# Reworked start of the scan phase: split input loads, first-chunk normalisation on the Vector engine, projection-weight preparation shared with the Scalar engine

A Trainium2 kernel in raw Bass, reviewed for correctness before it was run.

## The reference

~~~python
import numpy as np
import jax
import jax.numpy as jnp
def _softmax(x, axis=-1):
    return jax.nn.softmax(x, axis=axis)
def _gelu(x):
    return jax.nn.gelu(x, approximate=True)
def _silu(x):
    return jax.nn.silu(x)
def _sigmoid(x):
    return jax.nn.sigmoid(x)
def _layernorm(x, axis=-1, eps=1e-05):
    m = jnp.mean(x, axis=axis, keepdims=True)
    v = jnp.var(x, axis=axis, keepdims=True)
    return (x - m) / jnp.sqrt(v + eps)
def _scatter_add(tgt, idx, src, axis=0):
    return tgt.at[idx].add(src)
def _segment_sum(src, seg, n):
    return jax.ops.segment_sum(src, seg, n)
kernel_name = 'mk_seq_preln_d1_jaxref_r4_bfeaa9'
def setup_inputs(seed: int=0):
    np.random.seed(seed)
    _w = jnp.asarray
    def _L0_attn_setup():
        import jax, jax.numpy as jnp
        import numpy as np
        from jax import lax
        DIM = 256
        B, N = (4, 1024)
        def _rmsnorm(x, gamma):
            scale = jnp.asarray(x.shape[-1], x.dtype) ** 0.5
            norm = jnp.sqrt(jnp.sum(x * x, axis=-1, keepdims=True))
            return x / jnp.maximum(norm, 1e-12) * scale * gamma
        key = jax.random.key(seed)
        k1, k2 = jax.random.split(key)
        x = jax.random.normal(k1, (B, N, DIM), dtype=jnp.float32)
        w_qkva = jax.random.normal(k2, (3 * DIM, DIM), dtype=jnp.float32) * DIM ** (-0.5)
        gamma = jnp.ones((DIM,), dtype=jnp.float32)
        return {'x': x, 'w_qkva': w_qkva, 'gamma': gamma}
    _L0_attn_in = _L0_attn_setup()
    def _L0_ffn_setup():
        import jax, jax.numpy as jnp
        import numpy as np
        D_MODEL = 256
        HIDDEN = 1024
        NUM_ROUTED = 7
        TOP_K = 2
        def _swiglu(x_flat, wg, wu, wd):
            g = jnp.einsum('nd,edh->enh', x_flat, wg)
            u = jnp.einsum('nd,edh->enh', x_flat, wu)
            h = jax.nn.silu(g) * u
            return jnp.einsum('enh,ehd->end', h, wd)
        key = jax.random.key(seed)
        ks = jax.random.split(key, 8)
        s = 0.02
        return {'x': jax.random.normal(ks[0], (4, 512, D_MODEL), jnp.float32), 'router_w': jax.random.normal(ks[1], (NUM_ROUTED, D_MODEL), jnp.float32) * s, 'w_gate': jax.random.normal(ks[2], (NUM_ROUTED, D_MODEL, HIDDEN), jnp.float32) * s, 'w_up': jax.random.normal(ks[3], (NUM_ROUTED, D_MODEL, HIDDEN), jnp.float32) * s, 'w_down': jax.random.normal(ks[4], (NUM_ROUTED, HIDDEN, D_MODEL), jnp.float32) * s, 'sw_gate': jax.random.normal(ks[5], (1, D_MODEL, HIDDEN), jnp.float32) * s, 'sw_up': jax.random.normal(ks[6], (1, D_MODEL, HIDDEN), jnp.float32) * s, 'sw_down': jax.random.normal(ks[7], (1, HIDDEN, D_MODEL), jnp.float32) * s}
    _L0_ffn_in = _L0_ffn_setup()
    _d = {'L0_attn_x': _L0_attn_in['x'], 'L0_attn_w_qkva': _L0_attn_in['w_qkva'], 'L0_attn_gamma': _L0_attn_in['gamma'], 'L0_ffn_router_w': _L0_ffn_in['router_w'], 'L0_ffn_w_gate': _L0_ffn_in['w_gate'], 'L0_ffn_w_up': _L0_ffn_in['w_up'], 'L0_ffn_w_down': _L0_ffn_in['w_down'], 'L0_ffn_sw_gate': _L0_ffn_in['sw_gate'], 'L0_ffn_sw_up': _L0_ffn_in['sw_up'], 'L0_ffn_sw_down': _L0_ffn_in['sw_down']}
    _x0 = _d['L0_attn_x']
    _d['L0_attn_x'] = jax.random.normal(jax.random.fold_in(jax.random.key(seed), 1), (4, 1024, 256), dtype=_x0.dtype)
    del _x0
    return _d
def reference(L0_attn_x, L0_attn_w_qkva, L0_attn_gamma, L0_ffn_router_w, L0_ffn_w_gate, L0_ffn_w_up, L0_ffn_w_down, L0_ffn_sw_gate, L0_ffn_sw_up, L0_ffn_sw_down):
    def _L0_attn_ref(x, w_qkva, gamma):
        import jax, jax.numpy as jnp
        import numpy as np
        from jax import lax
        DIM = 256
        B, N = (4, 1024)
        def _rmsnorm(x, gamma):
            scale = jnp.asarray(x.shape[-1], x.dtype) ** 0.5
            norm = jnp.sqrt(jnp.sum(x * x, axis=-1, keepdims=True))
            return x / jnp.maximum(norm, 1e-12) * scale * gamma
        h = _rmsnorm(x, gamma)
        qkva = jnp.einsum('bnd,ed->bne', h, w_qkva)
        q, kv, a = jnp.split(qkva, 3, axis=-1)
        a = jax.nn.sigmoid(a)
        def binary_operator(e_i, e_j):
            a_i, kv_i = e_i
            a_j, kv_j = e_j
            return (a_j * a_i, a_j * kv_i + kv_j)
        _, y = lax.associative_scan(binary_operator, (a, kv), axis=1)
        return q * y
    def _L0_ffn_ref(x, router_w, w_gate, w_up, w_down, sw_gate, sw_up, sw_down):
        import jax, jax.numpy as jnp
        import numpy as np
        D_MODEL = 256
        HIDDEN = 1024
        NUM_ROUTED = 7
        TOP_K = 2
        def _swiglu(x_flat, wg, wu, wd):
            g = jnp.einsum('nd,edh->enh', x_flat, wg)
            u = jnp.einsum('nd,edh->enh', x_flat, wu)
            h = jax.nn.silu(g) * u
            return jnp.einsum('enh,ehd->end', h, wd)
        orig_shape = x.shape
        x_flat = x.reshape(-1, orig_shape[-1])
        N = x_flat.shape[0]
        logits = x_flat @ router_w.T
        top_vals, top_idx = jax.lax.top_k(logits, TOP_K)
        top_w = jax.nn.softmax(top_vals, axis=-1)
        combine = jnp.sum(jax.nn.one_hot(top_idx, NUM_ROUTED, dtype=x.dtype) * top_w[..., None], axis=1)
        routed_out = _swiglu(x_flat, w_gate, w_up, w_down)
        mixed = jnp.einsum('end,ne->nd', routed_out, combine)
        shared_out = _swiglu(x_flat, sw_gate, sw_up, sw_down)
        mixed = mixed + jnp.mean(shared_out, axis=0)
        return mixed.reshape(orig_shape)
    x = L0_attn_x
    x = x + _L0_attn_ref(_layernorm(x, axis=-1), L0_attn_w_qkva, L0_attn_gamma)
    x = x + _L0_ffn_ref(_layernorm(x, axis=-1), L0_ffn_router_w, L0_ffn_w_gate, L0_ffn_w_up, L0_ffn_w_down, L0_ffn_sw_gate, L0_ffn_sw_up, L0_ffn_sw_down)
    return x
_drawn_inputs = setup_inputs
def setup_inputs(seed=0):
    import zlib
    import numpy as np
    out = dict(_drawn_inputs(seed))
    spreads = {'L0_attn_gamma': (1.0, 0.2)}
    factors = {'L0_ffn_router_w': 4.691,
     'L0_ffn_w_gate': 3.991,
     'L0_ffn_w_up': 3.944,
     'L0_ffn_w_down': 3.948,
     'L0_ffn_sw_gate': 2.85,
     'L0_ffn_sw_up': 2.817,
     'L0_ffn_sw_down': 2.818}
    for name, (base, spread) in spreads.items():
        noise = np.random.default_rng([zlib.crc32(name.encode()), seed]).standard_normal(out[name].shape)
        drawn = base * np.exp(spread * noise) if base else spread * noise
        out[name] = jnp.asarray(drawn.astype(out[name].dtype))
    for name, factor in factors.items():
        out[name] = (out[name] * factor).astype(out[name].dtype)
    return out
~~~

## The kernel before

This version passed the check below.

Parts that the change does not touch are left out, as marked.

~~~python
from contextlib import ExitStack
import concourse.bass as bass
from concourse import mybir
F32 = mybir.dt.float32
F32R = mybir.dt.float32r
I32 = mybir.dt.int32
ALU = mybir.AluOpType
ACT = mybir.ActivationFunctionType
AX_X = mybir.AxisListType.X
P = 128
SLOT = 256
EPS = 1e-5
TINY2 = 1e-24
LOWEST = -3.0e38
def preln_scan_moe_kernel(nc, x, w_qkva, gamma, router_w, w_gate, w_up, w_down,
                          sw_gate, sw_up, sw_down, out):
    B, S, D = x.shape
    E, _, H = w_gate.shape
    N = B * S
    TILES = N // P
    CH = 512
    CT = CH // P
    NC = N // CH
    KD = D // P
    JH = H // P
    EP = 8
    TOP = 2
    ST = SLOT // P
    SHARED = N // SLOT
    SA = SHARED // 2
    SBN = SHARED - SA
    BLOCKS = (TOP * N + E * (P - 1)) // P
    NS = E - 1
    ROUTED = (BLOCKS - NS + 1) // 2
    FULL = ROUTED * SLOT
    THR = N // P
    COLS = NS + ROUTED * ST
    assert NS % 2 == 0 and ROUTED % 2 == 0 and COLS >= BLOCKS and (BLOCKS - E) // 2 < ROUTED
    GT = 8
    CHUNKS = TOP * TILES // GT
    PAIRS = JH // 2
    WPART = KD * H
# ... lines 43 to 45 left out
    z_dram = nc.dram_tensor("z_rows", [N, D], F32).ap()
    sorted_dram = nc.dram_tensor("sorted_rows", [COLS * P, D], F32).ap()
    y_dram = nc.dram_tensor("expert_rows", [TOP * N + COLS * P, D], F32).ap()
    BK = 32
    NBK = P // BK
    LD = 16 * NBK
# ... lines 52 to 57 left out
    with ExitStack() as ctx:
# ... lines 59 to 125 left out
        GR = 8
# ... lines 127 to 139 left out
        warmed = sb("warmed", [P, 1])
        stats1 = sb("stats1", [P, CT, 6])
        stats2 = sb("stats2", [P, CT, 6])
        mv1 = sb("mv1", [P, TILES, 2])
        mv2 = sb("mv2", [P, TILES, 2])
        var1 = sb("var1", [P, TILES])
        scale1 = sb("scale1", [P, TILES])
        bias1 = sb("bias1", [P, TILES])
        scale2 = sb("scale2", [P, TILES])
        bias2 = sb("bias2", [P, TILES])
        p_var, p_len = (sb(n, [P, CT]) for n in ("p_var", "p_len"))
        state = sb("state", [P, KD])
        iota_i = sb("iota_i", [P, 64], I32)
        iota_f = sb("iota_f", [P, 64])
        DESC, SLOTS = iota_f[:, 0:EP], iota_f[0:1, EP:EP + ROUTED]
        assert EP + ROUTED <= 48
        logits = sb("logits", [P, TILES, EP])
        first = sb("first", [P, TOP, TILES, EP])
        tmp = sb("tmp", [P, TILES, EP])
        count = sb("count", [P, EP, TILES])
# ... lines 160 to 169 left out
        idx_x = sb("idx_x", [P, COLS], I32)
        idx_y = sb("idx_y", [P, COLS], I32)
        owner_f = sb("owner_f", [1, NS + ROUTED])
        owner = sb("owner", [1, NS + ROUTED], I32)
        assert base[0] <= nc.sbuf_usable_end, base[0]
        ps = ctx.enter_context(nc.psum_tensor("ps", [P, 8, 512], F32))
        def sem(name):
            return ctx.enter_context(nc.semaphore(name))
        x_in = [sem(f"x_in{g}") for g in range(NC)]
        small_in = sem("small_in")
        raw_in = [sem(f"raw_in{k}") for k in range(3)]
        lone_in = [sem(f"lone_in{i}") for i in range(NS)]
        first_in = [sem("first_in0"), sem("first_in1")]
        consts = sem("consts")
        pool_step = sem("pool_step")
        dve_step = sem("dve_step")
        prep = sem("prep")
        prep_done = sem("prep_done")
        wT_made = sem("wT_made")
        wT_rounded = sem("wT_rounded")
        wT_split = sem("wT_split")
        mv1_taken = sem("mv1_taken")
        mv1_ready, mv2_ready = sem("mv1_ready"), sem("mv2_ready")
        scaled1 = sem("scaled1")
        h_ready1 = sem("h_ready1")
        hT_psum = sem("hT_psum")
        hT_rounded = sem("hT_rounded")
        hT_split = sem("hT_split")
        a_psum, kv_psum, q_psum = sem("a_psum"), sem("kv_psum"), sem("q_psum")
        a_ready = sem("a_ready")
        y_ready = sem("y_ready")
# ... lines 201 to 235 left out
        down_free = sem("down_free")
        half_added = sem("half_added")
        y_half = sem("y_half")
        y_out = [sem("y_out0"), sem("y_out1")]
        got_in = [sem(f"got_in{k}") for k in range(GR)]
        mixed = sem("mixed")
        outs = sem("outs")
        PARTS = (2, 1, 0)
        PART_BANKS = (0, 1, 6)
        WARM = 18
        R0 = SA + NS
        NB0 = R0 + ROUTED
        def blocks_of(i):
            return 1 if i < NS else ST
        def col_of(i):
            return i if i < NS else NS + (i - NS) * ST
        def signals(i):
            return 16 * sum(blocks_of(k) for k in range(i % 2, i + 1, 2))
        LISTED = 2 + CHUNKS // 2
        assert LISTED == SA - 2
        def place_of(j, p):
            return j * ST + (p % ST + p // ST * (TILES // 2))
        def h32_of(par, early):
            return h32_early[:, par, :, :] if early else ps[:, 7, :].rearrange("p (j n) -> p j n", j=2)
        block = ctx.enter_context(nc.Block())
        def raw_rows(gate, up, down):
            return (gate.rearrange("(p k) h -> p k h", p=P), up.rearrange("(p k) h -> p k h", p=P),
                    down.rearrange("(j p) d -> p j d", p=P))
        raw_v = [raw[:, 0, :].rearrange("p (k h) -> p k h", k=KD),
                 raw[:, 1, :].rearrange("p (k h) -> p k h", k=KD),
                 raw[:, 2, :].rearrange("p (j d) -> p j d", j=JH)]
        def parts_of(w):
            return [w[:, 0, :].rearrange("p (k h) -> p k h", k=KD),
                    w[:, 1, :].rearrange("p (k h) -> p k h", k=KD),
                    w[:, 2, :].rearrange("p (j d) -> p j d", j=JH)]
        @block.sync
        def _(sp):
            for g in range(NC):
                sp.dma_start(resid[:, g * CT:(g + 1) * CT, :], x_t[:, g * CT:(g + 1) * CT, :]
                             ).then_inc(x_in[g], 16)
                if g == 0:
                    sp.wait_ge(small_in, 48)
            def load_x(n, slot, dram, par):
                sp.wait_ge(xT_psum, n + 1)
                for a in range(NBK):
                    sp.dma_start(x_rows[a * BK:(a + 1) * BK, par, :, :], piece_of(dram, slot, SLOT, a)
                                 ).then_inc(x_ld[par], 16)
            for k, src in enumerate(raw_rows(sw_gate[0], sw_up[0], sw_down[0])):
                sp.dma_start(raw_v[k], src).then_inc(raw_in[k], 16)
            z_v = z_dram.rearrange("(g k p) d -> g p k d", p=P, k=CT)
            def store_z(g):
                sp.wait_ge(z_ready, g + 1)
                sp.dma_start(z_v[g], z_all[:, g * CT:(g + 1) * CT, :]).then_inc(z_out[g], 16)
            for g in range(NC - 1):
                store_z(g)
# ... lines 291 to 305 left out
            def rows_of_expert(i):
                e = sp.value_load(owner[0:1, bass.ds(i, 1)], min_val=0, max_val=E - 1)
                def of(w):
                    return w[bass.ds(e, 1)].rearrange("a r c -> (a r) c")
                return raw_rows(of(w_gate), of(w_up), of(w_down))
            def load_expert(r, m):
                load_w(rows_of_expert(r + NS), m)
            def load_all(i, dst, signal):
                sources = rows_of_expert(i)
                for k in (1, 0, 2):
                    sp.dma_start(parts_of(dst)[k], sources[k]).then_inc(signal, 16)
            def put_x(i):
                sp.wait_ge(gath[i % 2], signals(i))
# ... lines 319 to 323 left out
            def load_sorted(i):
                sp.wait_ge(x_put[i % 2], 16 * (i // 2 + 1))
                for a in range(NBK):
# ... lines 327 to 329 left out
                    else:
                        sp.dma_start(x_rows[a * BK:(a + 1) * BK, i % 2, :, :],
                                     piece_of(sorted_dram, i - NS + NS // ST, SLOT, a)).then_inc(x_ld[i % 2], 16)
            def put_pair(r, par, nth):
                sp.wait_ge(gath[par], nth)
                sp.dma_start(rows_of(sorted_dram, r + NS // ST), x_stage[:, par, :, :]).then_inc(x_put[par], 16)
            def load_pair(r, par, nth):
                sp.wait_ge(x_put[par], nth)
                for a in range(NBK):
                    sp.dma_start(x_rows[a * BK:(a + 1) * BK, par, :, :],
# ... lines 340 to 410 left out
        def _(pool):
# ... lines 412 to 415 left out
            def step(ins):
                own(ins)
                pool.wait_ge(pool_step, made[0])
            own(pool.memset(ident[:, :], 0.0))
            own(pool.memset(below[:, :], 1.0))
            own(pool.memset(ones[:, :], 1.0))
            own(pool.memset(eps[:, :], EPS))
            own(pool.memset(power[:, :], -0.5))
            own(pool.iota(iota_i[:, 0:EP], pattern=[[-1, EP]], base=EP, channel_multiplier=0))
            own(pool.iota(iota_i[:, EP:48], pattern=[[1, 48 - EP]], base=0, channel_multiplier=0))
# ... lines 426 to 428 left out
            pool.wait_ge(pool_step, made[0])
            pool.affine_select(out=ident[:, :], in_=ident[:, :], compare_op=ALU.not_equal, fill=1.0,
                               base=0, pattern=[[-1, P]], channel_multiplier=1).then_inc(consts, 1)
            pool.affine_select(out=below[:, :], in_=below[:, :], compare_op=ALU.is_gt, fill=0.0,
                               base=0, pattern=[[1, P]], channel_multiplier=-1).then_inc(consts, 1)
            pool.tensor_copy(iota_f[:, :], iota_i[:, :]).then_inc(consts, 1)
            pool.tensor_copy(count_f[:, :], count_i[:, 0:P]).then_inc(consts, 1)
            pool.tensor_copy(lane[:, :], count_i[:, P:P + 1]).then_inc(consts, 1)
            def inv_sqrt(out, a):
                step(pool.tensor_tensor(out, a, power[:, :], ALU.pow))
            def scales1(g):
                ts = slice(g * CT, (g + 1) * CT)
                pool.wait_ge(mv1_ready, g + 1)
                inv_sqrt(scale1[:, ts], var1[:, ts])
                step(pool.tensor_tensor(p_len[:, :], mv1[:, ts, 0], scale1[:, ts], ALU.mult))
                pool.tensor_scalar(bias1[:, ts], p_len[:, :], -1.0, None, ALU.mult
                                   ).then_inc(scaled1, 1)
                pool.wait_ge(scaled1, g + 1)
            def scales2(g):
                ts = slice(g * CT, (g + 1) * CT)
                pool.wait_ge(mv2_ready, g + 1)
                step(pool.tensor_tensor(p_var[:, :], mv2[:, ts, 1], eps[:, :], ALU.add))
                inv_sqrt(scale2[:, ts], p_var[:, :])
                step(pool.tensor_tensor(p_len[:, :], mv2[:, ts, 0], scale2[:, ts], ALU.mult))
                pool.tensor_scalar(bias2[:, ts], p_len[:, :], -1.0, None, ALU.mult
                                   ).then_inc(scaled2, 1)
                pool.wait_ge(scaled2, g + 1)
            def split_lo(k, m, buf, source=raw):
                pool.wait_ge(whi_ready[k], m + 1)
                pool.tensor_tensor(w_lo[buf][:, k, :], source[:, k, :], w_hi[buf][:, k, :].bitcast(F32),
                                   ALU.subtract).then_inc(wlo_ready[k], 1)
            pool.wait_ge(pool_step, made[0])
            for g in range(3):
# ... lines 462 to 507 left out
            for r in range(ROUTED):
                scatter_y(NS + r - 1)
                split_lo(2, r + 2, 1 - r % 2, raw if r else w_first[1])
                if r + 3 < ROUTED:
                    gather_x(NS + r + 3)
                if r + 3 <= ROUTED + 1:
                    split_lo(0, r + 3, r % 2)
            scatter_y(NS + ROUTED - 1)
        @block.scalar
        def _(act):
            for k, (dst, src) in enumerate((
                    (w_nat[:, :, :], w_qkva.rearrange("(e p) d -> p e d", p=P)),
                    (g_nat[:, :], gamma.rearrange("(k p) -> k p", p=P)),
                    (r_nat[:, :], router_w))):
                act.dma_start(dst, src).then_inc(small_in, 16)
            def h_rows(g):
                act.wait_ge(scaled1, g + 1)
                for t in range(g * CT, (g + 1) * CT):
                    last = act.activation(z_all[:, t, :], resid[:, t, :], ACT.Identity,
                                          scale=scale1[:, t:t + 1], bias=bias1[:, t:t + 1])
                last.then_inc(h_ready1, 1)
            act.wait_ge(consts, 5)
            act.activation(warmed[:, :], ones[:, 0:1], ACT.Sigmoid)
            h_rows(0)
            def x_hi(n, par):
                act.wait_ge(xT_psum, n + 3)
                act.activation(xs_hi[:, par, :, :], ps[:, 6, :].rearrange("p (k n) -> p k n", k=KD),
                               ACT.Copy).then_inc(xhi_ready, 1)
            def z_rows(g):
                act.wait_ge(scaled2, g + 1)
                for t in range(g * CT, (g + 1) * CT):
                    last = act.activation(z_all[:, t, :], resid[:, t, :], ACT.Identity,
                                          scale=scale2[:, t:t + 1], bias=bias2[:, t:t + 1])
                last.then_inc(z_ready, 1)
            def h_hi_part(g):
                act.wait_ge(hT_psum, g + 1)
                if g >= 2:
                    act.wait_ge(q_psum, g - 1)
                bank = 0 if g else 4
                act.activation(hT_hi[:, g % 2, :, :], ps[:, bank:bank + 2, :], ACT.Copy
                               ).then_inc(hT_rounded, 1)
            def zT_copy():
                act.wait_ge(zT_psum, 1)
                act.wait_ge(zT_ready, NC - 1)
                act.activation(zT[NC - 1][:, :, :], ps[:, 0:2, :], ACT.Copy).then_inc(zT_ready, 1)
            h_hi_part(0)
            h_rows(1)
            for g in range(NC):
                act.wait_ge(a_psum, g + 1)
                if g >= 2:
                    act.wait_ge(y_ready, g - 1)
                at = 2 + 2 * (g % 2)
                act.activation(a_sb[:, g % 2, :, :], ps[:, at:at + 2, :], ACT.Sigmoid
                               ).then_inc(a_ready, 1)
                if 1 <= g < NC - 2:
                    h_rows(g + 2)
                if g + 1 < NC:
                    h_hi_part(g + 1)
                else:
                    x_hi(0, 0)
                if g == 0:
                    h_rows(2)
                if g >= 1:
                    z_rows(g - 1)
                if 4 <= g < 7:
                    act.wait_ge(raw_in[g - 4], 16)
                    act.activation(w_hi[0][:, g - 4, :], raw[:, g - 4, :], ACT.Copy
                                   ).then_inc(whi_ready[g - 4], 1)
            def round_half(k, buf, source, half):
                cols = slice(half * WPART // 2, (half + 1) * WPART // 2)
                ins = act.activation(w_hi[buf][:, k, cols], source[:, k, cols], ACT.Copy)
                if half:
                    ins.then_inc(whi_ready[k], 1)
            def round_w(k, buf, load, half):
                if half == 0:
                    act.wait_ge(raw_in[k], load)
                round_half(k, buf, raw, half)
            def round_first(m, k, half):
                act.wait_ge(first_in[m - 1], 48)
                if m == 2:
                    act.wait_ge(down_psum, SA + 6)
                round_half(k, m - 1, w_first[m - 1], half)
            def lone(i, between=()):
                n = SA + i
# ... lines 592 to 603 left out
                act.wait_ge(y_free, i + 1)
                act.activation(y_rows[:, i % 2, 0, :], ps[:, 4, 0:D], ACT.Copy).then_inc(down_free, 1)
            def slot(n, u, r=None, down=None, gate_up=None, last=False, early=False, between=()):
                for p in range(PAIRS):
                    q = n * PAIRS + p
# ... lines 609 to 627 left out
                if r is not None:
                    act.wait_ge(down_psum, n + 2)
                    act.wait_ge(y_free, r)
                    act.activation(y_rows[:, u, :, :], ps[:, 4:6, D:2 * D], ACT.Copy).then_inc(y_half, 1)
            slot(0, 0, early=True, between={1: lambda: z_rows(NC - 1), 2: zT_copy})
            slot(1, 1, early=True)
            act.wait_ge(gap_ready, 1)
            act.activation(mix_w[:, 0, :], gap[:, :], ACT.Sigmoid).then_inc(mix_ready, 1)
            act.activation(mix_w[:, 1, :], gap[:, :], ACT.Sigmoid, scale=-1.0).then_inc(mix_ready, 1)
            for n in range(2, LISTED):
                slot(n, n % 2, early=True)
# ... lines 639 to 656 left out
            slot(NB0 - 1, 1, r=NS + ROUTED, down=16 * ROUTED)
            with act.Fori(0, SBN // 2 - 1) as i:
                for u in range(2):
                    slot(i * 2 + (NB0 + u), u)
            slot(NB0 + SBN - 2, 0)
            slot(NB0 + SBN - 1, 1, last=True)
        @block.tensor
        def _(pe):
            pe.wait_ge(consts, 5)
            pe.wait_ge(small_in, 48)
            pe.transpose(ps[:, 7, 0:KD], g_nat[:, :], ident[0:KD, 0:KD])
            for k in range(KD):
                last = pe.transpose(ps[:, 7, KD + k * E:KD + k * E + E],
                                    r_nat[:, :].rearrange("e (p k) -> e k p", k=KD)[:, k],
                                    ident[0:E, 0:E])
            last.then_inc(prep, 1)
            for part, bank in zip(PARTS, PART_BANKS):
                for k in range(KD):
                    for e in range(KD):
                        last = pe.transpose(ps[:, bank, k * D + e * P:k * D + (e + 1) * P],
                                            w_nat[:, part * KD + e, k * P:(k + 1) * P], ident[:, :])
                last.then_inc(prep, 1)
            def turn_h(g):
                pe.wait_ge(h_ready1, g + 1)
                if g >= 1:
                    pe.wait_ge(hT_split, g)
                if g >= 4:
                    pe.wait_ge(lg_ready, g - 3)
                bank = 0 if g else 4
                for kd in range(KD):
                    for k in range(CT):
                        last = pe.transpose(ps[:, bank + kd, k * P:(k + 1) * P],
                                            z_all[:, g * CT + k, kd * P:(kd + 1) * P], ident[:, :])
                last.then_inc(hT_psum, 1)
            def turn_last_z():
                pe.wait_ge(z_ready, NC)
                pe.wait_ge(gated, 5)
                for kd in range(KD):
                    for k in range(CT):
                        z = z_all[:, (NC - 1) * CT + k, :].rearrange("p (i k) -> p k i", k=KD)
                        last = pe.transpose(ps[:, kd, k * P:(k + 1) * P], z[:, kd], ident[:, :])
                last.then_inc(zT_psum, 1)
            def route(g, bank):
                pe.wait_ge(zT_ready, g + 1)
                if g >= 1:
                    pe.wait_ge(lg_ready, g)
                for k in range(CT):
                    for kd in range(KD):
                        last = pe.matmul(ps[:, bank, k * EP:k * EP + E],
                                         zT[g][:, kd, k * P:(k + 1) * P], rT[:, kd, 0:E],
                                         start=kd == 0, stop=kd == KD - 1)
                last.then_inc(lg_psum, 1)
            def project(g, part, bank, signal):
                c = g % 2
                for e in range(KD):
                    at = e * P
                    terms = [(w, h, kd) for kd in range(KD)
                             for w, h in ((wT_hi, hT_hi), (wT_hi, hT_lo), (wT_lo, hT_hi))]
                    for i, (w, h, kd) in enumerate(terms):
                        last = pe.matmul(ps[:, bank + e, :], w[:, part, kd, at:at + P], h[:, c, kd, :],
                                         start=i == 0, stop=i == len(terms) - 1)
                last.then_inc(signal, 1)
            def turn_back(g, bank):
                pe.wait_ge(o_ready, g + 1)
                if g >= 1:
                    pe.wait_ge(res_ready, g)
                for k in range(CT):
                    for e in range(KD):
                        at = (k % 2) * D + e * P
                        last = pe.transpose(ps[:, bank + k // 2, at:at + P],
                                            y_sb[:, g % 2, e, k * P:(k + 1) * P], ident[:, :])
                last.then_inc(o_psum, 1)
            turn_h(0)
            for _ in range(WARM):
                pe.transpose(ps[:, 3, 0:P], ident[:, :], ident[:, :])
            for g in range(NC):
                one = 2 + 2 * (g % 2)
                two = 6 - one
                pe.wait_ge(hT_split, g + 1)
                if g >= 1:
                    pe.wait_ge(y_ready, g)
                if g == 0:
                    pe.wait_ge(wT_split, 1)
                project(g, 2, one, a_psum)
                if g >= 1:
                    turn_back(g - 1, 6)
                if g >= 3:
                    route(g - 3, 0)
                if g >= 1:
                    pe.wait_ge(o_ready, g)
                if g == 0:
                    pe.wait_ge(wT_split, 2)
                project(g, 1, two, kv_psum)
                if g + 1 < NC:
                    turn_h(g + 1)
                pe.wait_ge(a_ready, g + 1)
                if g == 0:
                    pe.wait_ge(wT_split, 3)
                project(g, 0, one, q_psum)
            def last_back():
                turn_back(NC - 1, 4)
# ... lines 758 to 766 left out
            def list_part(c):
                pe.wait_ge(hot_made, c + 1)
                for i in range(GT):
                    last = pe.matmul(ps[:, 7, 0:2 * P], hot_lo[:, c % 2, i, :],
                                     hot_val[:, c % 2, i, :, :].rearrange("p v c -> p (v c)"),
                                     start=c == 0 and i == 0, stop=c == CHUNKS - 1 and i == GT - 1)
                last.then_inc(hot_used, 1)
            def slot(n, u, buf, m=None, between=(), down=None, skip=NS):
                pe.wait_ge(x_split, n - skip + 1)
                if m is not None:
                    for k in range(2):
                        pe.wait_ge(wlo_ready[k], m + 1)
# ... lines 779 to 847 left out
            for n in range(3, SA):
                c = 2 * (n - 3)
                at = (0, 2) if n == LISTED else (1, 5)
                slot(n, n % 2, 0, skip=0, between={} if c >= CHUNKS else {
                    at[0]: lambda c=c: list_part(c), at[1]: lambda c=c: list_part(c + 1)})
            for i in range(NS):
# ... lines 854 to 863 left out
        def _(dve):
            for s, n in ((xT_psum, 2), (gated, 2), (h_ready, 2), (down_psum, 1), (down_free, 1),
                         (y_free, 2)):
                dve.sem_inc(s, n)
            made = [0]
            def step(ins):
                made[0] += 1
                ins.then_inc(dve_step, 1)
                dve.wait_ge(dve_step, made[0])
            dve.memset(logits[:, :, E:EP], LOWEST)
            dve.memset(keep[:, :, 1:TILES], 1.0)
            step(dve.memset(keep[:, :, 0:1], 0.0))
            def statistics(g, stats, mv, signal):
                if g >= 1:
                    dve.wait_ge(signal, g)
                for k in range(CT):
                    last = dve.bn_stats(stats[:, k, :], resid[:, g * CT + k, :])
                step(last)
                for k in range(CT):
                    last = dve.bn_aggr(mv[:, g * CT + k, :], stats[:, k, :])
                last.then_inc(signal, 1)
                dve.wait_ge(signal, g + 1)
            def statistics1(g):
                dve.wait_ge(x_in[g], 16)
                statistics(g, stats1, mv1, mv1_taken)
                ts = slice(g * CT, (g + 1) * CT)
                step(dve.tensor_scalar(var1[:, ts], mv1[:, ts, 1], EPS, TINY2 / D, ALU.add, ALU.mult))
                dve.tensor_tensor(var1[:, ts], var1[:, ts], mv1[:, ts, 1], ALU.max
                                  ).then_inc(mv1_ready, 1)
            def h_lo_part(g):
                dve.wait_ge(hT_rounded, g + 1)
                bank = 0 if g else 4
                dve.tensor_tensor(hT_lo[:, g % 2, :, :], ps[:, bank:bank + 2, :],
                                  hT_hi[:, g % 2, :, :].bitcast(F32), ALU.subtract
                                  ).then_inc(hT_split, 1)
            def residual(g, bank=6, stats=True):
                dve.wait_ge(o_psum, g + 1)
                rows = resid[:, g * CT:(g + 1) * CT, :]
                back = ps[:, bank:bank + 2, :].rearrange("p b (k d) -> p (b k) d", d=D)
                dve.tensor_tensor(rows, back, rows, ALU.add).then_inc(res_ready, 1)
                if stats:
                    statistics2(g)
            def statistics2(g):
                dve.wait_ge(res_ready, g + 1)
                statistics(g, stats2, mv2, mv2_ready)
            def turn_z(g):
                dve.wait_ge(z_ld, LD * (g + 1))
# ... lines 911 to 915 left out
                last.then_inc(zT_ready, 1)
            def take_logits(g, bank):
                dve.wait_ge(lg_psum, g + 1)
                dve.tensor_copy(logits[:, g * CT:(g + 1) * CT, 0:E],
                                ps[:, bank, 0:CT * EP].rearrange("p (k e) -> p k e", e=EP)[:, :, 0:E]
                                ).then_inc(lg_ready, 1)
            def scan(g):
# ... lines 923 to 927 left out
                for e in range(KD):
                    last = dve.tensor_tensor_scan(y_sb[:, c, e, :], a_sb[:, c, e, :], ps[:, kv + e, :],
                                                  state[:, e:e + 1] if c else 0.0, ALU.mult, ALU.add)
                last.then_inc(y_ready, 1)
                dve.wait_ge(y_ready, g + 1)
                if c == 0:
                    step(dve.tensor_copy(state[:, :], y_sb[:, c, :, CH - 1]))
            def times_q(g):
                c, q = g % 2, 2 + 2 * (g % 2)
                dve.wait_ge(q_psum, g + 1)
                dve.tensor_tensor(y_sb[:, c, :, :], ps[:, q:q + 2, :], y_sb[:, c, :, :], ALU.mult
                                  ).then_inc(o_ready, 1)
            def turn_x(par, nth):
                dve.wait_ge(x_ld[par], nth)
                for k in range(KD):
                    half = ps[:, 6, k * SLOT:(k + 1) * SLOT]
                    last = dve.transpose(half.rearrange("p (b j) -> p b j", j=BK),
                                         x_rows[:, par, :, :].rearrange("p b (i k) -> p k b i", k=KD)[:, k])
                last.then_inc(xT_psum, 1)
            def turn_lone(par, nth):
                dve.wait_ge(x_ld[par], nth)
                for k in range(KD):
                    last = dve.transpose(xs_lone[:, par, k, 0:P].rearrange("p (b j) -> p b j", j=BK),
                                         x_rows[:, par, 0:P // BK, :].rearrange("p b (i k) -> p k b i", k=KD)[:, k])
                last.then_inc(xT_psum, 1)
            def x_lo(n, par):
                dve.wait_ge(xhi_ready, n + 1)
                dve.tensor_tensor(xs_lo[:, par, :, :], ps[:, 6, :].rearrange("p (k n) -> p k n", k=KD),
                                  xs_hi[:, par, :, :].bitcast(F32), ALU.subtract).then_inc(x_split, 1)
            def prepare(nth, part):
                dve.wait_ge(prep, nth + 2)
                turned = ps[:, PART_BANKS[nth], :].rearrange("p (k n) -> p k n", k=KD)
                dve.tensor_tensor(wT_32[:, part, :, :], turned,
                                  gT[:, :].unsqueeze(2).broadcast_to([P, KD, D]), ALU.mult
                                  ).then_inc(wT_made, 1)
                dve.wait_ge(wT_made, nth + 1)
                dve.tensor_copy(wT_hi[:, part, :, :], wT_32[:, part, :, :]).then_inc(wT_rounded, 1)
                dve.wait_ge(wT_rounded, nth + 1)
                dve.tensor_tensor(wT_lo[:, part, :, :], wT_32[:, part, :, :],
                                  wT_hi[:, part, :, :].bitcast(F32), ALU.subtract).then_inc(wT_split, 1)
            statistics1(0)
            dve.wait_ge(prep, 1)
            dve.tensor_copy(gT[:, :], ps[:, 7, 0:KD])
            dve.tensor_copy(rT[:, :, 0:E], ps[:, 7, KD:KD + KD * E].rearrange("p (k e) -> p k e", k=KD)
                            ).then_inc(prep_done, 1)
            dve.wait_ge(prep_done, 1)
            prepare(0, PARTS[0])
            prepare(1, PARTS[1])
            h_lo_part(0)
            statistics1(1)
            prepare(2, PARTS[2])
            statistics1(2)
            for g in range(NC):
                if g >= 1:
                    residual(g - 1)
                if g >= 3:
                    take_logits(g - 3, 0)
                if g == NC - 1:
                    turn_x(0, LD)
                scan(g)
                if g + 1 < NC:
                    h_lo_part(g + 1)
                else:
                    x_lo(0, 0)
                times_q(g)
                if g >= 2:
                    turn_z(g - 2)
                if g + 3 < NC:
                    statistics1(g + 3)
            residual(NC - 1, 4, stats=False)
            def over_experts(a):
                return a.unsqueeze(2).broadcast_to([P, TILES, EP])
            desc = DESC.unsqueeze(1).broadcast_to([P, TILES, EP])
            def choose(k):
                if k == 0:
# ... lines 1003 to 1008 left out
                step(dve.tensor_reduce(col[:, :], tmp[:, :, :], AX_X, ALU.max))
                step(dve.tensor_tensor(first[:, k, :, :], over_experts(col[:, :]), desc, ALU.is_equal))
                if k == 0:
                    step(dve.scalar_tensor_tensor(out=logits[:, :, :], in0=first[:, 0, :, :],
                                                  scalar=LOWEST, in1=logits[:, :, :],
                                                  op0=ALU.mult, op1=ALU.add))
# ... lines 1015 to 1127 left out
            def take_lists():
# ... lines 1129 to 1143 left out
                dve.tensor_copy(idx_y[:, :], rows_f[:, 0, :]).then_inc(listed, 1)
            def mix(j, u, nth):
                for k in range(TOP):
                    for p in range(2 * ST):
                        r = u * 2 * ST + p
                        if k == 0:
                            dve.wait_ge(got_in[r], nth)
                        else:
                            dve.wait_ge(mixed, j * (2 * TOP * ST) + (p + 1))
# ... lines 1153 to 1157 left out
            def split_lo(k, m, buf, source=raw):
# ... lines 1159 to 1163 left out
                ins.then_inc(wlo_ready[k], 1)
            def slot(n, u, nth, up=None, routed=False, shared=None, back=None, early=False, between=(), skip=NS, turn=None):
                for p in range(PAIRS):
                    q = n * PAIRS + p
                    par = p % 2
                    dve.wait_ge(silu_ready, q + 1)
                    hq = (n - skip) * PAIRS + p
                    dve.wait_ge(h_ready, hq + (1 if early else 2))
                    dve.tensor_tensor(h32_of(par, early), ps[:, 2 * par:2 * par + 2, SLOT:2 * SLOT],
                                      silu[:, par, :, :], ALU.mult).then_inc(gated, 1)
# ... lines 1174 to 1192 left out
                if shared is not None:
# ... lines 1194 to 1197 left out
                    dve.tensor_tensor(rows, ps[:, 4:6, 0:D], rows, ALU.add).then_inc(half_added, 1)
                    dve.wait_ge(half_added, (n if back is None else n - NB0 + SA) + 1)
                    dve.tensor_tensor(rows, ps[:, 4:6, D:2 * D], rows, ALU.add).then_inc(down_free, 1)
                    dve.wait_ge(down_free, n + 2)
                if routed:
                    dve.wait_ge(y_half, n - R0 + 1)
                    dve.tensor_tensor(y_rows[:, u, :, :], ps[:, 4:6, 0:D], y_rows[:, u, :, :], ALU.add
                                      ).then_inc(down_free, 1)
            def lone(i, nth, between=()):
                n = SA + i
                for p in range(PAIRS):
# ... lines 1209 to 1264 left out
_INS = ['L0_attn_x', 'L0_attn_w_qkva', 'L0_attn_gamma', 'L0_ffn_router_w', 'L0_ffn_w_gate',
        'L0_ffn_w_up', 'L0_ffn_w_down', 'L0_ffn_sw_gate', 'L0_ffn_sw_up', 'L0_ffn_sw_down']
def kernel(**inputs):
# ... lines 1268 to 1273 left out
    for name in _INS:
        a = _np.ascontiguousarray(inputs[name])
        arrays[f"in_{name}_dram"] = a
        args.append(nc.dram_tensor(f"in_{name}_dram", a.shape, _mybir.dt.from_np(a.dtype), kind="ExternalInput").ap())
    shape = inputs['L0_attn_x'].shape
    args.append(nc.dram_tensor("out_0_dram", shape, _mybir.dt.float32, kind="ExternalOutput").ap())
# ... lines 1280 to 1283 left out
~~~

## The change

The change shortens the time until the first projection matmul. Chunk 0 of `x` arrives in two halves and `w_qkva` in three parts, so statistics and weight transposes can begin on partial data. The Vector engine normalises chunk 0 tile by tile as `(x - mean) * scale`, while the Scalar engine scales and rounds two of the three weight parts. The first projection starts once the `kd = 0` half of the turned activations is split and waits for the other half inside its accumulation group.

~~~diff
--- before.py
+++ after.py
@@ -175,8 +175,13 @@
         ps = ctx.enter_context(nc.psum_tensor("ps", [P, 8, 512], F32))
         def sem(name):
             return ctx.enter_context(nc.semaphore(name))
         x_in = [sem(f"x_in{g}") for g in range(NC)]
+        x_half = [sem("x_half0"), sem("x_half1")]
+        w_in = [sem(f"w_in{part}") for part in range(3)]
+        h_first = sem("h_first")
+        hT_first_hi, hT_first_lo = sem("hT_first_hi"), sem("hT_first_lo")
+        wT_scaled = sem("wT_scaled")
         small_in = sem("small_in")
         raw_in = [sem(f"raw_in{k}") for k in range(3)]
         lone_in = [sem(f"lone_in{i}") for i in range(NS)]
         first_in = [sem("first_in0"), sem("first_in1")]
@@ -184,9 +189,8 @@
         pool_step = sem("pool_step")
         dve_step = sem("dve_step")
         prep = sem("prep")
         prep_done = sem("prep_done")
-        wT_made = sem("wT_made")
         wT_rounded = sem("wT_rounded")
         wT_split = sem("wT_split")
         mv1_taken = sem("mv1_taken")
         mv1_ready, mv2_ready = sem("mv1_ready"), sem("mv2_ready")
@@ -241,9 +245,9 @@
         mixed = sem("mixed")
         outs = sem("outs")
         PARTS = (2, 1, 0)
         PART_BANKS = (0, 1, 6)
-        WARM = 18
+        WARM = (14, 4)
         R0 = SA + NS
         NB0 = R0 + ROUTED
         def blocks_of(i):
             return 1 if i < NS else ST
@@ -269,13 +273,18 @@
                     w[:, 1, :].rearrange("p (k h) -> p k h", k=KD),
                     w[:, 2, :].rearrange("p (j d) -> p j d", j=JH)]
         @block.sync
         def _(sp):
-            for g in range(NC):
+            for half in range(2):
+                ts = slice(half * CT // 2, (half + 1) * CT // 2)
+                sp.dma_start(resid[:, ts, :], x_t[:, ts, :]).then_inc(x_half[half], 16)
+            w_v = w_qkva.rearrange("(e p) d -> p e d", p=P)
+            for part in PARTS:
+                es = slice(part * KD, (part + 1) * KD)
+                sp.dma_start(w_nat[:, es, :], w_v[:, es, :]).then_inc(w_in[part], 16)
+            for g in range(1, NC):
                 sp.dma_start(resid[:, g * CT:(g + 1) * CT, :], x_t[:, g * CT:(g + 1) * CT, :]
                              ).then_inc(x_in[g], 16)
-                if g == 0:
-                    sp.wait_ge(small_in, 48)
             def load_x(n, slot, dram, par):
                 sp.wait_ge(xT_psum, n + 1)
                 for a in range(NBK):
                     sp.dma_start(x_rows[a * BK:(a + 1) * BK, par, :, :], piece_of(dram, slot, SLOT, a)
@@ -438,8 +447,11 @@
                 step(pool.tensor_tensor(out, a, power[:, :], ALU.pow))
             def scales1(g):
                 ts = slice(g * CT, (g + 1) * CT)
                 pool.wait_ge(mv1_ready, g + 1)
+                if g == 0:
+                    pool.tensor_tensor(scale1[:, ts], var1[:, ts], power[:, :], ALU.pow).then_inc(scaled1, 1)
+                    return
                 inv_sqrt(scale1[:, ts], var1[:, ts])
                 step(pool.tensor_tensor(p_len[:, :], mv1[:, ts, 0], scale1[:, ts], ALU.mult))
                 pool.tensor_scalar(bias1[:, ts], p_len[:, :], -1.0, None, ALU.mult
                                    ).then_inc(scaled1, 1)
@@ -515,9 +527,8 @@
             scatter_y(NS + ROUTED - 1)
         @block.scalar
         def _(act):
             for k, (dst, src) in enumerate((
-                    (w_nat[:, :, :], w_qkva.rearrange("(e p) d -> p e d", p=P)),
                     (g_nat[:, :], gamma.rearrange("(k p) -> k p", p=P)),
                     (r_nat[:, :], router_w))):
                 act.dma_start(dst, src).then_inc(small_in, 16)
             def h_rows(g):
@@ -527,9 +538,18 @@
                                           scale=scale1[:, t:t + 1], bias=bias1[:, t:t + 1])
                 last.then_inc(h_ready1, 1)
             act.wait_ge(consts, 5)
             act.activation(warmed[:, :], ones[:, 0:1], ACT.Sigmoid)
-            h_rows(0)
+            def prepare(nth, part):
+                if nth == 0:
+                    act.wait_ge(prep_done, 1)
+                act.wait_ge(prep, nth + 2)
+                for k in range(KD):
+                    last = act.activation(wT_32[:, part, k, :], ps[:, PART_BANKS[nth], k * D:(k + 1) * D],
+                                          ACT.Identity, scale=gT[:, k:k + 1])
+                last.then_inc(wT_scaled, 1)
+                act.wait_ge(wT_scaled, nth + 1)
+                act.activation(wT_hi[:, part, :, :], wT_32[:, part, :, :], ACT.Copy).then_inc(wT_rounded, 1)
             def x_hi(n, par):
                 act.wait_ge(xT_psum, n + 3)
                 act.activation(xs_hi[:, par, :, :], ps[:, 6, :].rearrange("p (k n) -> p k n", k=KD),
                                ACT.Copy).then_inc(xhi_ready, 1)
@@ -549,9 +569,13 @@
             def zT_copy():
                 act.wait_ge(zT_psum, 1)
                 act.wait_ge(zT_ready, NC - 1)
                 act.activation(zT[NC - 1][:, :, :], ps[:, 0:2, :], ACT.Copy).then_inc(zT_ready, 1)
-            h_hi_part(0)
+            prepare(0, PARTS[0])
+            act.wait_ge(hT_psum, 1)
+            act.activation(hT_hi[:, 0, 0, :], ps[:, 4, :], ACT.Copy).then_inc(hT_first_hi, 1)
+            act.activation(hT_hi[:, 0, 1, :], ps[:, 5, :], ACT.Copy).then_inc(hT_rounded, 1)
+            prepare(1, PARTS[1])
             h_rows(1)
             for g in range(NC):
                 act.wait_ge(a_psum, g + 1)
                 if g >= 2:
@@ -662,28 +686,37 @@
             slot(NB0 + SBN - 1, 1, last=True)
         @block.tensor
         def _(pe):
             pe.wait_ge(consts, 5)
-            pe.wait_ge(small_in, 48)
+            for _ in range(WARM[0]):
+                pe.transpose(ps[:, 3, 0:P], ident[:, :], ident[:, :])
+            pe.wait_ge(small_in, 32)
             pe.transpose(ps[:, 7, 0:KD], g_nat[:, :], ident[0:KD, 0:KD])
             for k in range(KD):
                 last = pe.transpose(ps[:, 7, KD + k * E:KD + k * E + E],
                                     r_nat[:, :].rearrange("e (p k) -> e k p", k=KD)[:, k],
                                     ident[0:E, 0:E])
             last.then_inc(prep, 1)
-            for part, bank in zip(PARTS, PART_BANKS):
+            def turn_w(part, bank):
+                pe.wait_ge(w_in[part], 16)
                 for k in range(KD):
                     for e in range(KD):
                         last = pe.transpose(ps[:, bank, k * D + e * P:k * D + (e + 1) * P],
                                             w_nat[:, part * KD + e, k * P:(k + 1) * P], ident[:, :])
                 last.then_inc(prep, 1)
+            def turn_first():
+                for k in range(CT):
+                    pe.wait_ge(h_first, k + 1)
+                    for kd in range(KD):
+                        last = pe.transpose(ps[:, 4 + kd, k * P:(k + 1) * P],
+                                            z_all[:, k, kd * P:(kd + 1) * P], ident[:, :])
+                last.then_inc(hT_psum, 1)
             def turn_h(g):
-                pe.wait_ge(h_ready1, g + 1)
-                if g >= 1:
-                    pe.wait_ge(hT_split, g)
+                pe.wait_ge(h_ready1, g)
+                pe.wait_ge(hT_split, g)
                 if g >= 4:
                     pe.wait_ge(lg_ready, g - 3)
-                bank = 0 if g else 4
+                bank = 0
                 for kd in range(KD):
                     for k in range(CT):
                         last = pe.transpose(ps[:, bank + kd, k * P:(k + 1) * P],
                                             z_all[:, g * CT + k, kd * P:(kd + 1) * P], ident[:, :])
@@ -705,15 +738,17 @@
                         last = pe.matmul(ps[:, bank, k * EP:k * EP + E],
                                          zT[g][:, kd, k * P:(k + 1) * P], rT[:, kd, 0:E],
                                          start=kd == 0, stop=kd == KD - 1)
                 last.then_inc(lg_psum, 1)
-            def project(g, part, bank, signal):
+            def project(g, part, bank, signal, first=False):
                 c = g % 2
                 for e in range(KD):
                     at = e * P
                     terms = [(w, h, kd) for kd in range(KD)
                              for w, h in ((wT_hi, hT_hi), (wT_hi, hT_lo), (wT_lo, hT_hi))]
                     for i, (w, h, kd) in enumerate(terms):
+                        if first and e == 0 and i == len(terms) // KD:
+                            pe.wait_ge(hT_split, 1)
                         last = pe.matmul(ps[:, bank + e, :], w[:, part, kd, at:at + P], h[:, c, kd, :],
                                          start=i == 0, stop=i == len(terms) - 1)
                 last.then_inc(signal, 1)
             def turn_back(g, bank):
@@ -725,20 +760,24 @@
                         at = (k % 2) * D + e * P
                         last = pe.transpose(ps[:, bank + k // 2, at:at + P],
                                             y_sb[:, g % 2, e, k * P:(k + 1) * P], ident[:, :])
                 last.then_inc(o_psum, 1)
-            turn_h(0)
-            for _ in range(WARM):
+            turn_w(PARTS[0], PART_BANKS[0])
+            turn_first()
+            turn_w(PARTS[1], PART_BANKS[1])
+            turn_w(PARTS[2], PART_BANKS[2])
+            for _ in range(WARM[1]):
                 pe.transpose(ps[:, 3, 0:P], ident[:, :], ident[:, :])
             for g in range(NC):
                 one = 2 + 2 * (g % 2)
                 two = 6 - one
-                pe.wait_ge(hT_split, g + 1)
-                if g >= 1:
+                if g == 0:
+                    pe.wait_ge(hT_first_lo, 1)
+                    pe.wait_ge(wT_split, 1)
+                else:
+                    pe.wait_ge(hT_split, g + 1)
                     pe.wait_ge(y_ready, g)
-                if g == 0:
-                    pe.wait_ge(wT_split, 1)
-                project(g, 2, one, a_psum)
+                project(g, 2, one, a_psum, first=g == 0)
                 if g >= 1:
                     turn_back(g - 1, 6)
                 if g >= 3:
                     route(g - 3, 0)
@@ -872,25 +911,46 @@
                 dve.wait_ge(dve_step, made[0])
             dve.memset(logits[:, :, E:EP], LOWEST)
             dve.memset(keep[:, :, 1:TILES], 1.0)
             step(dve.memset(keep[:, :, 0:1], 0.0))
-            def statistics(g, stats, mv, signal):
+            def collect(g, stats, signal):
                 if g >= 1:
                     dve.wait_ge(signal, g)
                 for k in range(CT):
+                    if signal is mv1_taken and g == 0 and k % 2 == 0:
+                        dve.wait_ge(x_half[k // 2], 16)
                     last = dve.bn_stats(stats[:, k, :], resid[:, g * CT + k, :])
                 step(last)
+            def settle(g, stats, mv, signal):
                 for k in range(CT):
                     last = dve.bn_aggr(mv[:, g * CT + k, :], stats[:, k, :])
                 last.then_inc(signal, 1)
                 dve.wait_ge(signal, g + 1)
-            def statistics1(g):
-                dve.wait_ge(x_in[g], 16)
-                statistics(g, stats1, mv1, mv1_taken)
+            def statistics(g, stats, mv, signal):
+                collect(g, stats, signal)
+                settle(g, stats, mv, signal)
+            def collect1(g):
+                if g >= 1:
+                    dve.wait_ge(x_in[g], 16)
+                collect(g, stats1, mv1_taken)
+            def settle1(g):
+                settle(g, stats1, mv1, mv1_taken)
                 ts = slice(g * CT, (g + 1) * CT)
                 step(dve.tensor_scalar(var1[:, ts], mv1[:, ts, 1], EPS, TINY2 / D, ALU.add, ALU.mult))
                 dve.tensor_tensor(var1[:, ts], var1[:, ts], mv1[:, ts, 1], ALU.max
                                   ).then_inc(mv1_ready, 1)
+            def statistics1(g):
+                collect1(g)
+                settle1(g)
+            def first_rows():
+                dve.wait_ge(scaled1, 1)
+                for t in range(CT):
+                    dve.tensor_scalar(z_all[:, t, :], resid[:, t, :], mv1[:, t, 0:1], scale1[:, t:t + 1],
+                                      ALU.subtract, ALU.mult).then_inc(h_first, 1)
+            def first_lo(kd, rounded, signal):
+                dve.wait_ge(rounded, 1)
+                dve.tensor_tensor(hT_lo[:, 0, kd, :], ps[:, 4 + kd, :], hT_hi[:, 0, kd, :].bitcast(F32),
+                                  ALU.subtract).then_inc(signal, 1)
             def h_lo_part(g):
                 dve.wait_ge(hT_rounded, g + 1)
                 bank = 0 if g else 4
                 dve.tensor_tensor(hT_lo[:, g % 2, :, :], ps[:, bank:bank + 2, :],
@@ -953,29 +1013,32 @@
             def x_lo(n, par):
                 dve.wait_ge(xhi_ready, n + 1)
                 dve.tensor_tensor(xs_lo[:, par, :, :], ps[:, 6, :].rearrange("p (k n) -> p k n", k=KD),
                                   xs_hi[:, par, :, :].bitcast(F32), ALU.subtract).then_inc(x_split, 1)
+            def prepare_lo(nth, part):
+                dve.wait_ge(wT_rounded, nth + 1)
+                dve.tensor_tensor(wT_lo[:, part, :, :], wT_32[:, part, :, :],
+                                  wT_hi[:, part, :, :].bitcast(F32), ALU.subtract).then_inc(wT_split, 1)
             def prepare(nth, part):
                 dve.wait_ge(prep, nth + 2)
                 turned = ps[:, PART_BANKS[nth], :].rearrange("p (k n) -> p k n", k=KD)
-                dve.tensor_tensor(wT_32[:, part, :, :], turned,
-                                  gT[:, :].unsqueeze(2).broadcast_to([P, KD, D]), ALU.mult
-                                  ).then_inc(wT_made, 1)
-                dve.wait_ge(wT_made, nth + 1)
+                step(dve.tensor_tensor(wT_32[:, part, :, :], turned,
+                                       gT[:, :].unsqueeze(2).broadcast_to([P, KD, D]), ALU.mult))
                 dve.tensor_copy(wT_hi[:, part, :, :], wT_32[:, part, :, :]).then_inc(wT_rounded, 1)
-                dve.wait_ge(wT_rounded, nth + 1)
-                dve.tensor_tensor(wT_lo[:, part, :, :], wT_32[:, part, :, :],
-                                  wT_hi[:, part, :, :].bitcast(F32), ALU.subtract).then_inc(wT_split, 1)
+                prepare_lo(nth, part)
             statistics1(0)
             dve.wait_ge(prep, 1)
             dve.tensor_copy(gT[:, :], ps[:, 7, 0:KD])
             dve.tensor_copy(rT[:, :, 0:E], ps[:, 7, KD:KD + KD * E].rearrange("p (k e) -> p k e", k=KD)
                             ).then_inc(prep_done, 1)
             dve.wait_ge(prep_done, 1)
-            prepare(0, PARTS[0])
-            prepare(1, PARTS[1])
-            h_lo_part(0)
-            statistics1(1)
+            first_rows()
+            collect1(1)
+            prepare_lo(0, PARTS[0])
+            first_lo(0, hT_first_hi, hT_first_lo)
+            first_lo(1, hT_rounded, hT_split)
+            settle1(1)
+            prepare_lo(1, PARTS[1])
             prepare(2, PARTS[2])
             statistics1(2)
             for g in range(NC):
                 if g >= 1:
~~~

## The check

The check is the build for the chip, then a run in the instruction-level simulator with its race detector on. The run must end, and the outputs must be finite and agree with the reference within bounds. The ways it can end:

A. it passes
B. a data race: two accesses to the same memory (SBUF, PSUM or DRAM) that nothing orders, a PSUM bank conflict among them
C. a semaphore race: a wait that different increments can meet, or an increment or clear that is not ordered with a wait and can change what the wait sees
D. deadlock or hang: instructions wait on each other for ever, whether the build finds the cycle, the simulator stops, or the run times out
E. NaN or inf turns up in an output or on the way
F. wrong values: finite, but they differ from the reference by more than the check allows
G. a read of memory that was never written or still holds another tile's data, or an access out of bounds
H. the build refuses the kernel: no space, an operand or instruction that the hardware rules do not allow, or a check of the builder such as low-precision accumulation
I. the chip stops the program with an error

## The review, before the run

**Loads.** `x_half[0]` and `x_half[1]` cover tiles 0–1 and 2–3. `collect` waits on them at k = 0 and k = 2. Each `w_in[part]` carries one DMA of 16, and `turn_w` waits for 16. `small_in` now receives two DMAs and PE waits for 32. `x_in[0]` has no remaining visible waiter. The slices `part * KD` to `(part + 1) * KD` match the index `part * KD + e` in `turn_w`.

**Chunk 0 scale.** Pool's early return in `scales1(0)` raises `scaled1` to 1. `first_rows` waits for 1, and `scales1(1)` raises it to 2. That second increment needs `mv1_ready` 2, which DVE gives after `first_rows`, so it cannot meet the first wait. `bias1[:, 0:4]` stays unwritten. Its only visible reader is `h_rows`, now called for chunks 1 to 7 only.

**z_all.** DVE writes tile t and raises `h_first`; PE waits for `k + 1`. The later overwrite by `z_rows(0)` follows `scaled2`, which descends from PE's `turn_back(0)`, after `turn_first` in PE order.

**h_ready1.** The first increment now comes from `h_rows(1)`, and `turn_h(g)` waits for `g`. The total is 7 and the last wait is 7.

**Weight preparation.**
- `prep` reaches 1, 2, 3, 4. DVE waits for 1, ACT for 2 and 3, DVE for 4.
- ACT reads `gT` after `prep_done`, and waits on `wT_scaled` before it rounds its own output.
- `wT_rounded` has two incrementing engines: ACT twice, then DVE once. DVE has already passed `wait_ge(wT_rounded, 2)` in `prepare_lo(1)` before its own increment, so the order is fixed.
- `wT_split` still counts 1, 2, 3 for parts 2, 1, 0, as PE expects.

**Split first projection.** There are six terms, and `len(terms) // KD` is 3, exactly where `kd` becomes 1. Terms 0–2 need `hT_hi` and `hT_lo` at `kd = 0`; `hT_first_lo` covers both, because DVE waited for `hT_first_hi`. The inner `hT_split` wait covers `kd = 1`. Then `hT_rounded` and `hT_split` stand at 1, so `h_hi_part(1)` and `h_lo_part(1)` continue at 2.

**PSUM banks.**
- Bank 0 and bank 1 are read by ACT. PE rewrites them in `turn_h(1)` only after `wT_split` 2 and `h_ready1` 1.
- Banks 4 and 5: ACT reads 5 while DVE may read 4, which are different banks. The kv projection rewrites both after `hT_split` 1.
- Bank 6 is read by DVE before `wT_split` 3. The next PE write, `turn_back(0, 6)`, is later.
- Bank 3 takes warm-up transposes and then the projection, all on PE in order.

The Trainium skill's PSUM page treats two engines on one bank and quadrant as a collision, reads included. No such pair is left unordered here.

**Deadlock.** DVE's `first_rows` needs Pool and its own statistics. PE's `turn_first` needs `first_rows`. ACT's hi part needs `turn_first`. DVE's `first_lo` needs that, and `settle1(1)` follows. ACT's `h_rows(1)` needs `settle1(1)`, while `prepare(1)` before it needs only PE and `w_in[1]`. There is no cycle.

**Stats buffer.** `collect1(1)` waits for `mv1_taken` 1 before it overwrites `stats1`. Nothing touches `stats1` until `settle1(1)`.

**Legality and numerics.** The Identity activation takes a `[P, 1]` scale, and the default bias is already used by the Sigmoid calls. Both pointer scalars of `first_rows` appear to be fp32. `(x - mean) * scale` equals the old `x * scale + bias` up to rounding. A routing near-tie could flip, but that is unlikely.

**Least trust.** The omitted allocations deserve the least trust. `hT_hi[:, 0]` and `hT_lo[:, 0]` can now be written before PE has finished turning parts 1 and 0 of `w_nat`. An alias between those buffers would have been safe before and would race now. Nothing visible suggests one. An omitted use of `wT_made` or of the old `small_in` total would also break.

A 88%, B 4%, C 2%, D 2%, E 0.5%, F 1.5%, G 0.5%, H 1%, I 0.5%

Forecast: A

## The result

The version passed the check. It also gave the right result on a Trainium2 chip.

## Why

The riskiest place is the shared turning area in banks 4 and 5. PE fills both in `turn_first` and raises `hT_psum`. ACT then reads bank 4 and raises `hT_first_hi`, and reads bank 5 and raises `hT_rounded`. DVE reads bank 4 only after `first_lo(0, hT_first_hi, hT_first_lo)` has waited, so at most it reads bank 4 while ACT reads bank 5. Had that call waited on `hT_psum`, DVE could have read bank 4 beside ACT and read `hT_hi` before it was written (not run). PE writes banks 4 and 5 again in `project(g, 1, two, kv_psum)`, with `two` = 4 at g = 0. That comes after `pe.wait_ge(hT_split, 1)` inside the first projection, which follows all four reads.

The split accumulation group is right because the list of terms is ordered by `kd`. Six terms over `KD` = 2 put indices 0 to 2 at kd 0 and indices 3 to 5 at kd 1. The inner wait stands at `i == len(terms) // KD`, which is 3. The outer `hT_first_lo` wait covers the first half of both `hT_hi` and `hT_lo`, since DVE had waited for ACT's half. One index later, the fourth term would read `hT_hi` at kd 1 with nothing ordering it after ACT's write (not run).

The shifted count of `h_ready1` also matters. ACT no longer runs `h_rows(0)`, so its increments come from chunks 1 to 7, and `turn_h` waits for `g`. With the old `g + 1`, `turn_h(1)` would wait for 2. In ACT's program `h_rows(1)` comes first, then `h_hi_part(1)` at g = 0, then `h_rows(2)`. The second increment belongs to `h_rows(2)`, while `h_hi_part(1)` waits for the `hT_psum` that `turn_h(1)` raises. PE and ACT would have waited on each other (not run).

In the weight preparation, banks 0 and 1 now have ACT as reader. ACT waits `act.wait_ge(wT_scaled, nth + 1)` after each pair of scaled copies, so both reads are finished before `h_rows(1)` raises `h_ready1`. PE writes the banks again only after that increment, and also after `wT_split` 2. Bank 6 is read by DVE in `prepare(2, PARTS[2])`; PE waits for `wT_split` 3 before `project(g, 0, one, q_psum)`, and `turn_back(0, 6)` follows in the next trip.

`wT_rounded` is raised by ACT twice and by DVE once. DVE's own increment comes after `prepare_lo(1, PARTS[1])`, which waits for 2, so no wait can be met by the wrong engine's increment. `scaled1` is similar: its second increment needs `mv1_ready` 2, which DVE gives in `settle1(1)`, after `first_rows` has passed its wait for 1.

The chunk 0 rows keep their value. `ALU.subtract, ALU.mult` with the mean and `scale1` gives the same expression as the old scale and bias up to rounding, so `bias1` for those tiles is not needed.

No run with a part left out is shown. The passing run does not say how close the comparison came to its bounds, nor whether the start became faster. The allocations are partly omitted, so freedom from a harmful alias among `w_nat`, `hT_hi` and `hT_lo` rests on the passing race detector, not on a printed line.

## On a chip

The check counts a PSUM bank conflict that nothing orders as a failure, but how its detector treats two reads of one bank is not shown. On the chip, the Trainium skill's PSUM page says, two engines that meet in one bank and quadrant raise an error and can spoil data even when both only read. In the changed start the semaphores keep ACT and DVE from reading one bank at the same time, and the reported chip run gave the right result; how often it was run is not shown.

## The review in hindsight

The forecast of a pass was right. The deciding steps were the index count, "`len(terms) // KD` is 3, exactly where `kd` becomes 1", and the bank ledger, "ACT reads 5 while DVE may read 4, which are different banks". The count "The total is 7 and the last wait is 7" closed the shifted semaphore.

One small gap is real. The review says ACT reads `gT` after `prep_done`, but that increment sits on the later `rT` copy and not on the `gT` copy. The step therefore leans on the two DVE copies finishing in order, which the review did not say. The run passed with it.

## What to carry to other kernels

When one producer step moves to another engine, recount every semaphore it used to raise: where an increment has gone away, each later wait on that semaphore must drop by as much, and a missed shift can close a cycle at the first trip. When a wait moves inside an accumulation group, list the terms in issue order and check that the wait stands before the first term that reads the late half. When two engines share freshly written PSUM, follow each bank separately, reads against reads included, as the Trainium skill's PSUM page requires.
